# Reordering of the Vector-engine work per Runge-Kutta stage, and of the Pool engine's bias add, in a semaphore-ordered RK4 recurrence

A Trainium2 kernel in raw Bass, reviewed for correctness before it was run.

## The reference

~~~python
import numpy as np
import jax
import jax.numpy as jnp
def _softmax(x, axis=-1):
    return jax.nn.softmax(x, axis=axis)
def _gelu(x):
    return jax.nn.gelu(x, approximate=True)
def _silu(x):
    return jax.nn.silu(x)
def _sigmoid(x):
    return jax.nn.sigmoid(x)
def _layernorm(x, axis=-1, eps=1e-05):
    m = jnp.mean(x, axis=axis, keepdims=True)
    v = jnp.var(x, axis=axis, keepdims=True)
    return (x - m) / jnp.sqrt(v + eps)
def _scatter_add(tgt, idx, src, axis=0):
    return tgt.at[idx].add(src)
def _segment_sum(src, seg, n):
    return jax.ops.segment_sum(src, seg, n)
kernel_name = 'mk_cond_resid_d1_seqx_r4_2e2794'
def setup_inputs(seed: int=0):
    np.random.seed(seed)
    _w = jnp.asarray
    def _rec_inputs():
        import jax
        import jax.numpy as jnp
        _rk = jax.random.key(seed)
        x = 8.748e-05 + 1 * jax.random.normal(jax.random.fold_in(_rk, 1), (16, 256, 512), jnp.float32)
        _lenS = 256 - jax.random.randint(jax.random.fold_in(_rk, 7), (16,), 0, max(1, 256 // 4) + 1, jnp.int32)
        _lenS2 = 256 - jax.random.randint(jax.random.fold_in(_rk, 8), (16,), 0, max(1, 256 // 4) + 1, jnp.int32)
        cond_2048 = -9.80646e-05 + 1.00041 * jax.random.normal(jax.random.fold_in(_rk, 11), (16, 512), jnp.float32)
        return (x, cond_2048)
    x, cond_2048 = _rec_inputs()
    def _L0_cond_setup():
        import jax, jax.numpy as jnp
        import numpy as np
        DT = 0.01
        EPSILON = 0.08
        ALPHA = 0.7
        BETA = 0.8
        CLAMP = 20.0
        B, T, N = (64, 128, 512)
        def _derivative(q, p, drive, coupling, bias):
            i_couple = jnp.tanh(q) @ coupling.T
            dq = q - q ** 3 / 3.0 - p + drive + i_couple + bias
            dp = EPSILON * (q + ALPHA - BETA * p)
            return (dq, dp)
        def _rk4_step(q, p, drive, coupling, bias):
            dq1, dp1 = _derivative(q, p, drive, coupling, bias)
            dq2, dp2 = _derivative(q + 0.5 * DT * dq1, p + 0.5 * DT * dp1, drive, coupling, bias)
            dq3, dp3 = _derivative(q + 0.5 * DT * dq2, p + 0.5 * DT * dp2, drive, coupling, bias)
            dq4, dp4 = _derivative(q + DT * dq3, p + DT * dp3, drive, coupling, bias)
            q_next = q + DT / 6.0 * (dq1 + 2 * dq2 + 2 * dq3 + dq4)
            p_next = p + DT / 6.0 * (dp1 + 2 * dp2 + 2 * dp3 + dp4)
            q_next = jnp.clip(q_next, -CLAMP, CLAMP)
            p_next = jnp.clip(p_next, -CLAMP, CLAMP)
            return (q_next, p_next)
        key = jax.random.key(seed)
        k1, k2, k3, k4 = jax.random.split(key, 4)
        return {'q0': jax.random.normal(k1, (B, N), dtype=jnp.float32), 'p0': jax.random.normal(k2, (B, N), dtype=jnp.float32), 'input_drive_seq': jax.random.normal(k3, (B, T, N), dtype=jnp.float32), 'coupling': jax.random.normal(k4, (N, N), dtype=jnp.float32) * 0.01, 'bias': jnp.zeros((N,), dtype=jnp.float32)}
    _L0_cond_all = _L0_cond_setup()
    _L0_cond_in = {k: v for k, v in _L0_cond_all.items() if k in ('coupling', 'bias')}
    del _L0_cond_all
    return {'x': x, 'cond_2048': cond_2048, 'L0_cond_coupling': _L0_cond_in['coupling'], 'L0_cond_bias': _L0_cond_in['bias']}
def reference(x, cond_2048, L0_cond_coupling, L0_cond_bias):
    import jax
    import jax.numpy as jnp
    def _L0_cond_ref(q0, p0, input_drive_seq, coupling, bias):
        import jax, jax.numpy as jnp
        import numpy as np
        DT = 0.01
        EPSILON = 0.08
        ALPHA = 0.7
        BETA = 0.8
        CLAMP = 20.0
        B, T, N = (64, 128, 512)
        def _derivative(q, p, drive, coupling, bias):
            i_couple = jnp.tanh(q) @ coupling.T
            dq = q - q ** 3 / 3.0 - p + drive + i_couple + bias
            dp = EPSILON * (q + ALPHA - BETA * p)
            return (dq, dp)
        def _rk4_step(q, p, drive, coupling, bias):
            dq1, dp1 = _derivative(q, p, drive, coupling, bias)
            dq2, dp2 = _derivative(q + 0.5 * DT * dq1, p + 0.5 * DT * dp1, drive, coupling, bias)
            dq3, dp3 = _derivative(q + 0.5 * DT * dq2, p + 0.5 * DT * dp2, drive, coupling, bias)
            dq4, dp4 = _derivative(q + DT * dq3, p + DT * dp3, drive, coupling, bias)
            q_next = q + DT / 6.0 * (dq1 + 2 * dq2 + 2 * dq3 + dq4)
            p_next = p + DT / 6.0 * (dp1 + 2 * dp2 + 2 * dp3 + dp4)
            q_next = jnp.clip(q_next, -CLAMP, CLAMP)
            p_next = jnp.clip(p_next, -CLAMP, CLAMP)
            return (q_next, p_next)
        drive_tbn = jnp.swapaxes(input_drive_seq, 0, 1)
        def scan_fn(carry, drive):
            q, p = carry
            q, p = _rk4_step(q, p, drive, coupling, bias)
            return ((q, p), q)
        (_, _), q_trace_tbn = jax.lax.scan(scan_fn, (q0, p0), drive_tbn)
        return jnp.swapaxes(q_trace_tbn, 0, 1)
    x = x + _L0_cond_ref(cond_2048, cond_2048, x, L0_cond_coupling, L0_cond_bias)
    return x
_drawn_inputs = setup_inputs
def setup_inputs(seed=0):
    import zlib
    import numpy as np
    out = dict(_drawn_inputs(seed))
    spreads = {'L0_cond_bias': (0.0, 0.1)}
    factors = {}
    for name, (base, spread) in spreads.items():
        noise = np.random.default_rng([zlib.crc32(name.encode()), seed]).standard_normal(out[name].shape)
        drawn = base * np.exp(spread * noise) if base else spread * noise
        out[name] = jnp.asarray(drawn.astype(out[name].dtype))
    for name, factor in factors.items():
        out[name] = (out[name] * factor).astype(out[name].dtype)
    return out
~~~

## The kernel before

This version passed the check below.

~~~python
import concourse.bass as bass
from concourse import mybir
from contextlib import ExitStack
fp32 = mybir.dt.float32
fp16 = mybir.dt.float16
u32 = mybir.dt.uint32
ALU = mybir.AluOpType
ACT = mybir.ActivationFunctionType
AX = mybir.AxisListType
DT, EPSILON, ALPHA, BETA, CLAMP = 0.01, 0.08, 0.7, 0.8, 20.0
LO = 2048.0
H3 = [0.5 * DT, DT, DT / 6]
H_OF = [0, 0, 1, 2]
G_TIMES = [H3[m] / H3[0] for m in H_OF]
ONE_THIRD, TWO_THIRDS = 11184810 / 2.0 ** 25, 11184811 / 2.0 ** 24
def build(nc, x, cond, coupling, bias, out):
    B, T, N = x.shape
    P = 128
    J = N // P
    F = J * B
    K = 4
    CH = 8
    NCH = T // CH
    ROWS = B * CH
    SG = K * CH
    JJ = P // ROWS
    YJ = J // JJ
    x_chunks = x.rearrange("b (c t) n -> c b t n", t=CH)
    out_chunks = out.rearrange("b (c t) (h jj n) -> c jj b t h n", t=CH, jj=JJ, n=P)
    ctx = ExitStack()
    with ctx:
        def sb(name, shape, dt=fp32):
            return ctx.enter_context(nc.sbuf_tensor(name, shape, dt))
        def bank(name):
            return ctx.enter_context(nc.psum_tensor(name, [P, 512], fp32))
        def sem(name):
            return ctx.enter_context(nc.semaphore(name))
        ident = sb("ident", [P, P])
        c_nat = sb("c_nat", [P, J, N])
        w_scaled = sb("w_scaled", [P, N])
        w_rest = sb("w_rest", [P, N])
        w_hi = sb("w_hi", [P, J, N], fp16)
        w_lo = sb("w_lo", [P, J, N], fp16)
        c_top = sb("c_top", [P, 4])
        inv_s = sb("inv_s", [P, 1])
        s_up = sb("s_up", [P, 1])
        scales = sb("scales", [P, 4])
        bounds = sb("bounds", [P, 2])
        cond_nat = sb("cond_nat", [B, N])
        bias_nat = sb("bias_nat", [J, P])
        bias3 = sb("bias3", [P, 3, F])
        x_nat = sb("x_nat", [ROWS, N])
        x_t = sb("x_t", [P, CH, F])
        x3 = sb("x3", [P, 3, F])
        drive3 = sb("drive3", [P, 3, F])
        y_t = sb("y_t", [P, F * CH])
        y_nat = sb("y_nat", [P, YJ, P])
        q_in = sb("q_in", [P, K, F])
        q0 = sb("q0", [P, F])
        p_in = sb("p_in", [P, K, F])
        p_new = sb("p_new", [P, F])
        t_hilo = sb("t_hilo", [P, J, 2, B], fp16)
        t_full = sb("t_full", [P, F])
        spare = sb("spare", [P, 16])
        t_lo_top = sb("t_lo_top", [P, 2])
        q_sq = sb("q_sq", [P, F])
        cubic = sb("cubic", [P, F])
        q_drive = sb("q_drive", [P, 2, F])
        base = sb("base", [P, K, F])
        pre = sb("pre", [P, K, F])
        part = sb("part", [P, F])
        leak = sb("leak", [P, K, F])
        alpha3 = sb("alpha3", [P, 3, F])
        p_off = sb("p_off", [P, 2, F])
        base_last = sb("base_last", [P, F])
        slope0 = sb("slope0", [P, F])
        dq = sb("dq", [P, F])
        dq_third = sb("dq_third", [P, F])
        q_middle = sb("q_middle", [P, F])
        q_last = sb("q_last", [P, F])
        thirds = sb("thirds", [P, F])
        pool_spare = sb("pool_spare", [P, CH])
        leak_twice = sb("leak_twice", [P, 2, F])
        leak_sum = sb("leak_sum", [P, 4, F])
        q_true = sb("q_true", [P, F])
        g_banks = [bank(f"g_ps{i}") for i in range(4)]
        g_ps = [[g_banks[2 * odd + h][:, 0:F].rearrange("p (j part b) -> p j part b", j=J // 2, part=2)
                 for h in range(2)] for odd in range(2)]
        wt_ps = g_banks[0:2]
        x_ps = bank("x_ps")[:, 0:F * CH]
        y_ps = bank("y_ps")[:, 0:YJ * P].rearrange("p (h n) -> p h n", n=P)
        setup_ps = bank("setup_ps")[:, 0:F + J]
        ident_zeroed, ident_ready = sem("ident_zeroed"), sem("ident_ready")
        coupling_in, cond_in, bias_in = sem("coupling_in"), sem("cond_in"), sem("bias_in")
        top_of_rows, top_of_all, setup_chain = sem("top_of_rows"), sem("top_of_all"), sem("setup_chain")
        weights_turned, weights_taken = sem("weights_turned"), sem("weights_taken")
        setup_turned, bias_ready, scales_ready = sem("setup_turned"), sem("bias_ready"), sem("scales_ready")
        x_in, x_turned = sem("x_in"), sem("x_turned")
        y_turned, y_out_ready, y_stored = sem("y_turned"), sem("y_out_ready"), sem("y_stored")
        x_next, drive_ready, q_clipped, p_clipped = sem("x_next"), sem("drive_ready"), sem("q_clipped"), sem("p_clipped")
        p_off_ready, q_drive_ready, q_unscaled = sem("p_off_ready"), sem("q_drive_ready"), sem("q_unscaled")
        y_done, sum_chain, q_middle_ready, leaks_summed = (sem("y_done"), sem("sum_chain"), sem("q_middle_ready"),
                                                         sem("leaks_summed"))
        base_ready, base0_ready, slope_ready, p_summed = sem("base_ready"), sem("base0_ready"), sem("slope_ready"), sem("p_summed")
        leak_ready, sq_ready, cubic_ready, pre_ready = (sem("leak_ready"), sem("sq_ready"), sem("cubic_ready"),
                                                        sem("pre_ready"))
        q_ready, th_hi, th_full, th_lo = ([sem(f"{name}{h}") for h in range(2)]
                                          for name in ("q_ready", "th_hi", "th_full", "th_lo"))
        coupled, part_ready = ([sem(f"{name}{h}") for h in range(2)] for name in ("coupled", "part_ready"))
        HJ, HF = J // 2, F // 2
        def half(t, h):
            return t[:, h * HF:(h + 1) * HF].rearrange("p (j b) -> p j b", j=HJ)
        def over_chunks(eng, body):
            body(0, True, False)
            with eng.Fori(1, NCH - 1) as i:
                body(i, False, False)
            body(NCH - 1, False, True)
        block = ctx.enter_context(nc.Block())
        @block.sync
        def _(sp):
            sp.dma_start(c_nat[:, :, :], coupling.rearrange("(j p) m -> p j m", p=P)).then_inc(coupling_in, 16)
            sp.dma_start(cond_nat[:, :], cond).then_inc(cond_in, 16)
            sp.dma_start(bias_nat[:, :], bias.rearrange("(j p) -> j p", p=P)).then_inc(bias_in, 16)
            sp.dma_start(x_nat[:, :], x_chunks[0]).then_inc(x_in, 16)
            def chunk(i, first, last):
                if not last:
                    sp.wait_ge(x_turned, i + 1)
                if not first:
                    store(i - 1)
                    sp.wait_ge(y_stored, 16 * JJ * i)
                if not last:
                    sp.dma_start(x_nat[:, :], x_chunks[i + 1]).then_inc(x_in, 16)
            def store(c):
                sp.wait_ge(y_out_ready, c + 1)
                for jj in range(JJ):
                    sp.dma_start(out_chunks[c, jj], y_nat[jj * ROWS:(jj + 1) * ROWS, :, :]).then_inc(y_stored, 16)
            over_chunks(sp, chunk)
            store(NCH - 1)
            sp.wait_ge(y_stored, 16 * JJ * NCH)
        @block.tensor
        def _(pe):
            pe.wait_ge(ident_ready, 1)
            pe.wait_ge(cond_in, 16)
            for j in range(J):
                pe.transpose(setup_ps[:, j * B:(j + 1) * B], cond_nat[:, j * P:(j + 1) * P], ident[0:B, 0:B])
            pe.wait_ge(bias_in, 16)
            pe.transpose(setup_ps[:, F:F + J], bias_nat[:, :], ident[0:J, 0:J]).then_inc(setup_turned, 1)
            pe.wait_ge(coupling_in, 16)
            for k in range(J):
                if k >= 2:
                    pe.wait_ge(weights_taken, k - 1)
                for j in range(J):
                    last = pe.transpose(wt_ps[k % 2][:, j * P:(j + 1) * P], c_nat[:, j, k * P:(k + 1) * P], ident[:, :])
                last.then_inc(weights_turned, 1)
            def turn_x(c):
                for j in range(J):
                    last = pe.transpose(x_ps[:, j * ROWS:(j + 1) * ROWS], x_nat[:, j * P:(j + 1) * P],
                                        ident[0:ROWS, 0:ROWS])
                last.then_inc(x_turned, 1)
            def turn_y(c):
                pe.wait_ge(y_done, CH * (c + 1))
                for h in range(YJ):
                    last = pe.transpose(y_ps[:, h, :], y_t[:, h * P:(h + 1) * P], ident[:, :])
                last.then_inc(y_turned, 1)
            pe.wait_ge(x_in, 16)
            turn_x(0)
            pe.wait_ge(weights_taken, J)
            def block_products(odd, j, k, w, out_cols, t_cols, start=False, stop=False):
                return pe.matmul(g_ps[odd][j // HJ][:, j % HJ, out_cols, :], w[:, k, j * P:(j + 1) * P], t_hilo[:, k, t_cols, :],
                                 start=start, stop=stop, skip_group_check=True)
            def couple(n, odd, x_load=None):
                for h in range(2):
                    pe.wait_ge(th_hi[h], n + 1)
                    for j in range(J):
                        for k in range(h * HJ, (h + 1) * HJ):
                            block_products(odd, j, k, w_lo, 1, 0, start=(j % HJ == 0 and k == 0))
                for h in range(2):
                    pe.wait_ge(th_lo[h], n + 1)
                    for jh in range(2):
                        if jh == 1 and h == 0 and x_load is not None:
                            pe.wait_ge(x_in, 16 * (x_load + 1))
                        for j in range(jh * HJ, (jh + 1) * HJ):
                            for k in range(h * HJ, (h + 1) * HJ):
                                last = block_products(odd, j, k, w_hi, slice(0, 2), slice(0, 2), stop=(k == J - 1))
                        if h == 1:
                            last.then_inc(coupled[jh], 1)
            def chunk(i, first, last):
                for s in range(CH):
                    for k in range(K):
                        if s == CH - 1 and k == 1 and not last:
                            couple(SG * i + K * s + k, k % 2, x_load=i + 1)
                        else:
                            couple(SG * i + K * s + k, k % 2)
                        if s == 0 and k == 2 and not first:
                            turn_y(i - 1)
                        if s == CH - 1 and k == 1 and not last:
                            turn_x(i + 1)
            over_chunks(pe, chunk)
            turn_y(NCH - 1)
        @block.scalar
        def _(act):
            act.preload_act_table(ACT.Tanh)
            act.wait_ge(scales_ready, 1)
            scale_regs = []
            for m in range(4):
                reg = act.alloc_register(f"scale{m}")
                act.reg_load(reg, scales[0:1, m:m + 1].bitcast(u32))
                scale_regs.append(reg)
            one_over_s, s_h = scale_regs[0], scale_regs[1:]
            def take_x(step, s):
                src = x_ps[:, s:F * CH:CH]
                act.copy(x_t[:, s, :], src)
                for m in range(3):
                    last = act.activation(x3[:, m, :], src, ACT.Copy, scale=s_h[m])
                last.then_inc(x_next, 1)
            act.wait_ge(x_turned, 1)
            take_x(0, 0)
            def tanh_parts(n, k, step):
                for h in range(2):
                    act.wait_ge(q_ready[h], n + 1)
                    act.activation(t_hilo[:, h * HJ:(h + 1) * HJ, 0, :], half(q_in[:, k, :], h), ACT.Tanh,
                                   scale=one_over_s).then_inc(th_hi[h], 1)
                    act.activation(t_full[:, h * HF:(h + 1) * HF], q_in[:, k, h * HF:(h + 1) * HF], ACT.Tanh,
                                   scale=one_over_s).then_inc(th_full[h], 1)
                if k == 0:
                    act.wait_ge(q_clipped, step + 1)
                act.activation(q_sq[:, :], q0[:, :] if k == 0 else q_in[:, k, :], ACT.Square,
                               scale=one_over_s).then_inc(sq_ready, 1)
                if k == 0:
                    act.activation(q_true[:, :], q0[:, :], ACT.Copy, scale=one_over_s).then_inc(q_unscaled, 1)
            def chunk(i, first, last):
                for s in range(CH):
                    for k in range(K):
                        step = CH * i + s
                        tanh_parts(SG * i + K * s + k, k, step)
                        if k == 2 and not (last and s == CH - 1):
                            act.wait_ge(drive_ready, step + 1)
                            if s == CH - 1:
                                act.wait_ge(x_turned, i + 2)
                            take_x(step + 1, (s + 1) % CH)
                        if s == 0 and k == 3 and not first:
                            take_y(i - 1)
            def take_y(c):
                act.wait_ge(y_turned, c + 1)
                act.copy(y_nat[:, :, :], y_ps[:, :, :]).then_inc(y_out_ready, 1)
            over_chunks(act, chunk)
            act.wait_ge(y_stored, 16 * JJ * (NCH - 1))
            act.wait_ge(q_clipped, T + 1)
            act.activation(q_true[:, :], q0[:, :], ACT.Copy, scale=one_over_s).then_inc(q_unscaled, 1)
            take_y(NCH - 1)
        LINKS = 7
        @block.gpsimd
        def _(pool):
            nc.gpsimd.memset(ident[:, :], 0.0).then_inc(ident_zeroed, 1)
            pool.wait_ge(ident_zeroed, 1)
            nc.gpsimd.affine_select(out=ident[:, :], in_=ident[:, :], compare_op=ALU.not_equal, fill=1.0, base=0,
                                    pattern=[[-1, P]], channel_multiplier=1).then_inc(ident_ready, 1)
            pool.wait_ge(top_of_rows, 1)
            nc.gpsimd.partition_all_reduce(c_top[:, 3:4], c_top[:, 2:3], P, bass.bass_isa.ReduceOp.max).then_inc(top_of_all, 1)
            pool.wait_ge(bias_ready, 1)
            def add_bias(step):
                pool.wait_ge(x_next, step + 1)
                pool.tensor_tensor(drive3[:, :, :], x3[:, :, :], bias3[:, :, :], ALU.add).then_inc(drive_ready, 1)
            add_bias(0)
            def finish_step(step, s):
                pool.wait_ge(q_unscaled, step + 2)
                pool.tensor_tensor(y_t[:, s:F * CH:CH], q_true[:, :], x_t[:, s, :], ALU.add).then_inc(y_done, 1)
            def chunk(i, first, last):
                for s in range(CH):
                    step = CH * i + s
                    n = SG * i + K * s
                    links = [0]
                    def link(ins):
                        links[0] += 1
                        ins.then_inc(sum_chain, 1)
                        return LINKS * step + links[0]
                    def add(dst, a, b):
                        return pool.tensor_tensor(dst, a, b, ALU.add)
                    def less(dst, a, b):
                        return pool.tensor_tensor(dst, a, b, ALU.subtract)
                    pool.wait_ge(p_clipped, step + 1)
                    add(p_off[:, :, :], p_in[:, 0, :].unsqueeze(1).broadcast_to([P, 2, F]),
                        alpha3[:, 0:2, :]).then_inc(p_off_ready, 1)
                    pool.wait_ge(q_clipped, step + 1)
                    pool.wait_ge(drive_ready, step + 1)
                    add(q_drive[:, :, :], drive3[:, 0:2, :],
                        q0[:, :].unsqueeze(1).broadcast_to([P, 2, F])).then_inc(q_drive_ready, 1)
                    pool.wait_ge(leak_ready, n + 1)
                    link(add(leak_sum[:, 0, :], leak[:, 0, :], alpha3[:, 2, :]))
                    if not (first and s == 0):
                        finish_step(step - 1, (s - 1) % CH)
                    pool.wait_ge(leak_ready, n + 2)
                    moved = link(less(dq[:, :], q_in[:, 1, :], q0[:, :]))
                    twice = link(add(leak_twice[:, 0, :], leak[:, 1, :], leak[:, 1, :]))
                    pool.wait_ge(sum_chain, moved)
                    third = link(pool.tensor_tensor(dq_third[:, :], dq[:, :], thirds[:, :], ALU.mult))
                    pool.wait_ge(sum_chain, twice)
                    link(add(leak_sum[:, 1, :], leak_twice[:, 0, :], leak_sum[:, 0, :]))
                    pool.wait_ge(sum_chain, third)
                    add(q_middle[:, :], dq_third[:, :], drive3[:, 2, :]).then_inc(q_middle_ready, 1)
                    pool.wait_ge(leak_ready, n + 3)
                    twice = link(add(leak_twice[:, 1, :], leak[:, 2, :], leak[:, 2, :]))
                    pool.wait_ge(sum_chain, twice)
                    twice = link(add(leak_sum[:, 2, :], leak_twice[:, 1, :], leak_sum[:, 1, :]))
                    pool.wait_ge(leak_ready, n + 4)
                    pool.wait_ge(sum_chain, twice)
                    add(leak_sum[:, 3, :], leak[:, 3, :], leak_sum[:, 2, :]).then_inc(leaks_summed, 1)
                    if not (last and s == CH - 1):
                        add_bias(step + 1)
                        pool.wait_ge(p_summed, step + 1)
                        add(pool_spare[:, s:s + 1], bounds[:, 0:1], bounds[:, 1:2])
                        pool.tensor_scalar(p_in[:, 0, :], p_new[:, :], bounds[:, 0:1], bounds[:, 1:2], ALU.min,
                                           ALU.max).then_inc(p_clipped, 1)
                    assert links[0] == LINKS
            over_chunks(pool, chunk)
            finish_step(T - 1, CH - 1)
        @block.vector
        def _(dve):
            links = [0]
            def link(ins):
                links[0] += 1
                ins.then_inc(setup_chain, 1)
                dve.wait_ge(setup_chain, links[0])
            dve.wait_ge(coupling_in, 16)
            link(dve.tensor_reduce(c_top[:, 0:1], c_nat[:, :, :], AX.XY, ALU.max))
            link(dve.tensor_reduce(c_top[:, 1:2], c_nat[:, :, :], AX.XY, ALU.min))
            dve.scalar_tensor_tensor(c_top[:, 2:3], c_top[:, 1:2], -1.0, c_top[:, 0:1], ALU.mult,
                                     ALU.max).then_inc(top_of_rows, 1)
            dve.wait_ge(top_of_all, 1)
            link(dve.tensor_scalar(inv_s[:, :], c_top[:, 3:4], H3[0], 2.0 ** -60, ALU.mult, ALU.max))
            link(dve.tensor_scalar(s_up[:, :].bitcast(u32), inv_s[:, :].bitcast(u32), 0x7F800000, None, ALU.bitwise_and))
            link(dve.tensor_scalar(inv_s[:, :], s_up[:, :], 2.0 ** -14, None, ALU.mult))
            link(dve.reciprocal(s_up[:, :], inv_s[:, :]))
            for m in range(3):
                link(dve.tensor_scalar(scales[:, 1 + m:2 + m], s_up[:, :], H3[m], None, ALU.mult))
            link(dve.tensor_scalar(bounds[:, 0:1], s_up[:, :], CLAMP, None, ALU.mult))
            link(dve.tensor_scalar(bounds[:, 1:2], s_up[:, :], -CLAMP, None, ALU.mult))
            dve.tensor_copy(scales[:, 0:1], inv_s[:, :]).then_inc(scales_ready, 1)
            dve.wait_ge(setup_turned, 1)
            for m in range(3):
                bias_cols = setup_ps[:, F:F + J].unsqueeze(2).broadcast_to([P, J, B])
                link(dve.tensor_scalar(bias3[:, m, :].rearrange("p (j b) -> p j b", j=J), bias_cols, scales[:, 1 + m:2 + m], None,
                                       ALU.mult))
            for m, a in enumerate((H3[0] * EPSILON * ALPHA, H3[1] * EPSILON * ALPHA, 6 * ALPHA)):
                link(dve.memset(part[:, :], a))
                link(dve.tensor_scalar(alpha3[:, m, :], part[:, :], s_up[:, 0:1], None, ALU.mult))
            link(dve.memset(thirds[:, :], 1.0 / 3.0))
            dve.tensor_scalar(p_in[:, 0, :], setup_ps[:, 0:F], s_up[:, 0:1], None, ALU.mult).then_inc(p_clipped, 1)
            dve.tensor_scalar(q_in[:, 0, :], setup_ps[:, 0:F], s_up[:, 0:1], None, ALU.mult).then_inc(bias_ready, 1)
            for k in range(J):
                dve.wait_ge(weights_turned, k + 1)
                link(dve.tensor_scalar(w_scaled[:, :], wt_ps[k % 2][:, :], H3[0], s_up[:, 0:1], ALU.mult, ALU.mult))
                link(dve.tensor_copy(w_hi[:, k, :], w_scaled[:, :]))
                link(dve.scalar_tensor_tensor(w_rest[:, :], w_hi[:, k, :], -1.0, w_scaled[:, :], ALU.mult, ALU.add))
                dve.tensor_scalar(w_lo[:, k, :], w_rest[:, :], LO, None, ALU.mult).then_inc(weights_taken, 1)
                dve.wait_ge(weights_taken, k + 1)
            for h in range(2):
                dve.sem_inc(q_ready[h], 1)
            SPARES = 16
            spares = [0]
            def clip_q(n):
                dve.wait_ge(q_ready[1], n + 1)
                dve.tensor_scalar(q0[:, :], q_in[:, 0, :], bounds[:, 0:1], bounds[:, 1:2], ALU.min,
                                  ALU.max).then_inc(q_clipped, 1)
            def split_tanh(n, h):
                carry(th_full[h], n)
                dve.tensor_tensor_reduce(t_hilo[:, h * HJ:(h + 1) * HJ, 1, :], half(t_full, h),
                                         t_hilo[:, h * HJ:(h + 1) * HJ, 0, :], LO, 0.0, ALU.subtract, ALU.max,
                                         t_lo_top[:, h:h + 1]).then_inc(th_lo[h], 1)
            def take_leak(k, q):
                dve.scalar_tensor_tensor(leak[:, k, :], p_in[:, k, :], -BETA, q, ALU.mult,
                                         ALU.add).then_inc(leak_ready, 1)
            def next_p(k):
                return dve.scalar_tensor_tensor(p_in[:, k + 1, :], leak[:, k, :], H3[H_OF[k]] * EPSILON,
                                                p_off[:, H_OF[k], :], ALU.mult, ALU.add)
            def less_p(k):
                on = q_last[:, :] if k == 3 else q_drive[:, H_OF[k], :]
                ins = dve.scalar_tensor_tensor(base[:, k, :], p_in[:, k, :], -H3[H_OF[k]], on, ALU.mult, ALU.add)
                if k == K - 1:
                    ins.then_inc(base_ready, 1)
            def carry(semaphore, n):
                dve.wait_ge(semaphore, n + 1)
                spares[0] = (spares[0] + 1) % SPARES
                dve.memset(spare[:, spares[0]:spares[0] + 1], 0.0)
            def take_cubic(n, q):
                dve.wait_ge(sq_ready, n + 1)
                dve.scalar_tensor_tensor(cubic[:, :], q_sq[:, :], -3.0, q, ALU.add, ALU.mult).then_inc(cubic_ready, 1)
            def take_pre(k, base_k):
                dve.scalar_tensor_tensor(pre[:, k, :], cubic[:, :], -H3[H_OF[k]] / 3.0, base_k, ALU.mult,
                                         ALU.add).then_inc(pre_ready, 1)
            def ahead(n, k, step):
                if k == 0:
                    clip_q(n)
                    carry(drive_ready, step)
                    dve.wait_ge(p_clipped, step + 1)
                    dve.scalar_tensor_tensor(slope0[:, :], p_in[:, 0, :], -H3[0], drive3[:, 0, :], ALU.mult,
                                             ALU.add).then_inc(slope_ready, 1)
                    split_tanh(n, 0)
                    split_tanh(n, 1)
                    take_cubic(n, q0[:, :])
                    dve.wait_ge(slope_ready, step + 1)
                    dve.tensor_tensor(base[:, 0, :], slope0[:, :], q0[:, :], ALU.add).then_inc(base0_ready, 1)
                    take_leak(k, q0[:, :])
                    dve.wait_ge(base0_ready, step + 1)
                    take_pre(k, base[:, k, :])
                    dve.wait_ge(p_off_ready, step + 1)
                    dve.wait_ge(leak_ready, n + 1)
                    next_p(k)
                elif k < K - 1:
                    if k == 1:
                        dve.wait_ge(q_drive_ready, step + 1)
                    less_p(k)
                    dve.wait_ge(q_ready[1], n + 1)
                    take_leak(k, q_in[:, k, :])
                    if k == 2:
                        dve.wait_ge(q_middle_ready, step + 1)
                        dve.scalar_tensor_tensor(q_last[:, :], q_in[:, 2, :], TWO_THIRDS, q_middle[:, :], ALU.mult, ALU.add)
                    split_tanh(n, 0)
                    split_tanh(n, 1)
                    take_cubic(n, q_in[:, k, :])
                    dve.wait_ge(leak_ready, n + 1)
                    next_p(k)
                    dve.wait_ge(cubic_ready, n + 1)
                    take_pre(k, base[:, k, :])
                else:
                    less_p(k)
                    dve.wait_ge(q_ready[1], n + 1)
                    take_leak(k, q_in[:, k, :])
                    dve.wait_ge(base_ready, step + 1)
                    dve.scalar_tensor_tensor(base_last[:, :], q_in[:, 3, :], ONE_THIRD, base[:, 3, :], ALU.mult,
                                             ALU.add)
                    split_tanh(n, 0)
                    split_tanh(n, 1)
                    take_cubic(n, q_in[:, k, :])
                    dve.wait_ge(leaks_summed, step + 1)
                    dve.scalar_tensor_tensor(p_new[:, :], leak_sum[:, 3, :], DT * EPSILON / 6.0, p_in[:, 0, :],
                                             ALU.mult, ALU.add).then_inc(p_summed, 1)
                    dve.wait_ge(cubic_ready, n + 1)
                    take_pre(k, base_last[:, :])
            def close(n, k):
                for h in range(2):
                    if h == 0:
                        carry(pre_ready, n)
                    dve.wait_ge(coupled[h], n + 1)
                    dve.scalar_tensor_tensor(half(part, h), g_ps[k % 2][h][:, :, 1, :], G_TIMES[k] / LO,
                                             half(pre[:, k, :], h), ALU.mult, ALU.add).then_inc(part_ready[h], 1)
                for h in range(2):
                    dve.wait_ge(part_ready[h], n + 1)
                    dve.scalar_tensor_tensor(half(q_in[:, (k + 1) % K, :], h), g_ps[k % 2][h][:, :, 0, :], G_TIMES[k],
                                             half(part, h), ALU.mult, ALU.add).then_inc(q_ready[h], 1)
            ahead(0, 0, 0)
            def chunk(i, first, last):
                for s in range(CH):
                    for k in range(K):
                        n = SG * i + K * s + k
                        step = CH * i + s
                        close(n, k)
                        if k < K - 1:
                            ahead(n + 1, k + 1, step)
                        elif not (last and s == CH - 1):
                            ahead(n + 1, 0, step + 1)
            over_chunks(dve, chunk)
            clip_q(K * T)
_INS = ["x", "cond_2048", "L0_cond_coupling", "L0_cond_bias"]
def kernel(**inputs):
    import numpy as _np
    import concourse.bacc as _bacc
    from concourse import mybir as _mybir
    from concourse.bass_utils import run_bass_kernel_spmd as _run
    nc = _bacc.Bacc("TRN2", target_bir_lowering=False, num_devices=1)
    arrays, args = {}, []
    for name in _INS:
        a = _np.ascontiguousarray(inputs[name])
        arrays[f"in_{name}"] = a
        args.append(nc.dram_tensor(f"in_{name}", a.shape, _mybir.dt.from_np(a.dtype), kind="ExternalInput").ap())
    shape = tuple(inputs["x"].shape)
    args.append(nc.dram_tensor("out_0", shape, _mybir.dt.float32, kind="ExternalOutput").ap())
    build(nc, *args)
    r = _run(nc, [arrays], core_ids=[0])
    return r.results[0]["out_0"]
~~~

## The change

The change shortens the critical path of each RK4 step. In stage 0, `base[:, 0, :]` is computed between the two tanh splits, and the prediction of `p_in[:, 1, :]` is deferred until stage 0 has been closed, with a new semaphore `p1_ready` ordering it against its first reader. Stage 1 gets its own branch, in which the leak is taken between the two tanh splits. On Pool, the next step's drive is prepared before the last leak arrives, so that `p_clipped` follows `p_summed` without a bias add in the way.

~~~diff
--- before.py
+++ after.py
@@ -100,9 +100,9 @@
         x_next, drive_ready, q_clipped, p_clipped = sem("x_next"), sem("drive_ready"), sem("q_clipped"), sem("p_clipped")
         p_off_ready, q_drive_ready, q_unscaled = sem("p_off_ready"), sem("q_drive_ready"), sem("q_unscaled")
         y_done, sum_chain, q_middle_ready, leaks_summed = (sem("y_done"), sem("sum_chain"), sem("q_middle_ready"),
                                                          sem("leaks_summed"))
-        base_ready, base0_ready, slope_ready, p_summed = sem("base_ready"), sem("base0_ready"), sem("slope_ready"), sem("p_summed")
+        base_ready, p1_ready, slope_ready, p_summed = sem("base_ready"), sem("p1_ready"), sem("slope_ready"), sem("p_summed")
         leak_ready, sq_ready, cubic_ready, pre_ready = (sem("leak_ready"), sem("sq_ready"), sem("cubic_ready"),
                                                         sem("pre_ready"))
         q_ready, th_hi, th_full, th_lo = ([sem(f"{name}{h}") for h in range(2)]
                                           for name in ("q_ready", "th_hi", "th_full", "th_lo"))
@@ -301,13 +301,14 @@
                     pool.wait_ge(leak_ready, n + 3)
                     twice = link(add(leak_twice[:, 1, :], leak[:, 2, :], leak[:, 2, :]))
                     pool.wait_ge(sum_chain, twice)
                     twice = link(add(leak_sum[:, 2, :], leak_twice[:, 1, :], leak_sum[:, 1, :]))
+                    if not (last and s == CH - 1):
+                        add_bias(step + 1)
                     pool.wait_ge(leak_ready, n + 4)
                     pool.wait_ge(sum_chain, twice)
                     add(leak_sum[:, 3, :], leak[:, 3, :], leak_sum[:, 2, :]).then_inc(leaks_summed, 1)
                     if not (last and s == CH - 1):
-                        add_bias(step + 1)
                         pool.wait_ge(p_summed, step + 1)
                         add(pool_spare[:, s:s + 1], bounds[:, 0:1], bounds[:, 1:2])
                         pool.tensor_scalar(p_in[:, 0, :], p_new[:, :], bounds[:, 0:1], bounds[:, 1:2], ALU.min,
                                            ALU.max).then_inc(p_clipped, 1)
@@ -370,10 +371,12 @@
             def take_leak(k, q):
                 dve.scalar_tensor_tensor(leak[:, k, :], p_in[:, k, :], -BETA, q, ALU.mult,
                                          ALU.add).then_inc(leak_ready, 1)
             def next_p(k):
-                return dve.scalar_tensor_tensor(p_in[:, k + 1, :], leak[:, k, :], H3[H_OF[k]] * EPSILON,
-                                                p_off[:, H_OF[k], :], ALU.mult, ALU.add)
+                ins = dve.scalar_tensor_tensor(p_in[:, k + 1, :], leak[:, k, :], H3[H_OF[k]] * EPSILON,
+                                               p_off[:, H_OF[k], :], ALU.mult, ALU.add)
+                if k == 0:
+                    ins.then_inc(p1_ready, 1)
             def less_p(k):
                 on = q_last[:, :] if k == 3 else q_drive[:, H_OF[k], :]
                 ins = dve.scalar_tensor_tensor(base[:, k, :], p_in[:, k, :], -H3[H_OF[k]], on, ALU.mult, ALU.add)
                 if k == K - 1:
@@ -395,27 +398,37 @@
                     dve.wait_ge(p_clipped, step + 1)
                     dve.scalar_tensor_tensor(slope0[:, :], p_in[:, 0, :], -H3[0], drive3[:, 0, :], ALU.mult,
                                              ALU.add).then_inc(slope_ready, 1)
                     split_tanh(n, 0)
+                    dve.wait_ge(slope_ready, step + 1)
+                    dve.tensor_tensor(base[:, 0, :], slope0[:, :], q0[:, :], ALU.add)
                     split_tanh(n, 1)
                     take_cubic(n, q0[:, :])
-                    dve.wait_ge(slope_ready, step + 1)
-                    dve.tensor_tensor(base[:, 0, :], slope0[:, :], q0[:, :], ALU.add).then_inc(base0_ready, 1)
+                    dve.wait_ge(p_off_ready, step + 1)
                     take_leak(k, q0[:, :])
-                    dve.wait_ge(base0_ready, step + 1)
+                    dve.wait_ge(cubic_ready, n + 1)
                     take_pre(k, base[:, k, :])
-                    dve.wait_ge(p_off_ready, step + 1)
+                elif k == 1:
+                    carry(q_drive_ready, step)
+                    dve.wait_ge(leak_ready, n)
+                    next_p(0)
+                    dve.wait_ge(p1_ready, step + 1)
+                    less_p(k)
+                    split_tanh(n, 0)
+                    dve.wait_ge(q_ready[1], n + 1)
+                    take_leak(k, q_in[:, k, :])
+                    split_tanh(n, 1)
+                    take_cubic(n, q_in[:, k, :])
                     dve.wait_ge(leak_ready, n + 1)
                     next_p(k)
-                elif k < K - 1:
-                    if k == 1:
-                        dve.wait_ge(q_drive_ready, step + 1)
+                    dve.wait_ge(cubic_ready, n + 1)
+                    take_pre(k, base[:, k, :])
+                elif k == 2:
                     less_p(k)
                     dve.wait_ge(q_ready[1], n + 1)
                     take_leak(k, q_in[:, k, :])
-                    if k == 2:
-                        dve.wait_ge(q_middle_ready, step + 1)
-                        dve.scalar_tensor_tensor(q_last[:, :], q_in[:, 2, :], TWO_THIRDS, q_middle[:, :], ALU.mult, ALU.add)
+                    dve.wait_ge(q_middle_ready, step + 1)
+                    dve.scalar_tensor_tensor(q_last[:, :], q_in[:, 2, :], TWO_THIRDS, q_middle[:, :], ALU.mult, ALU.add)
                     split_tanh(n, 0)
                     split_tanh(n, 1)
                     take_cubic(n, q_in[:, k, :])
                     dve.wait_ge(leak_ready, n + 1)
~~~

## The check

The check is the build for the chip, then a run in the instruction-level simulator with its race detector on. The run must end, and the outputs must be finite and agree with the reference within bounds. The ways it can end:

A. it passes
B. a data race: two accesses to the same memory (SBUF, PSUM or DRAM) that nothing orders, a PSUM bank conflict among them
C. a semaphore race: a wait that different increments can meet, or an increment or clear that is not ordered with a wait and can change what the wait sees
D. deadlock or hang: instructions wait on each other for ever, whether the build finds the cycle, the simulator stops, or the run times out
E. NaN or inf turns up in an output or on the way
F. wrong values: finite, but they differ from the reference by more than the check allows
G. a read of memory that was never written or still holds another tile's data, or an access out of bounds
H. the build refuses the kernel: no space, an operand or instruction that the hardware rules do not allow, or a check of the builder such as low-precision accumulation
I. the chip stops the program with an error

## The review, before the run

The arithmetic is unchanged: same operands, constants and roundings. The risk lies in ordering and counts.

**Deferred `next_p(0)` (DVE).**
- It reads `leak[:, 0, :]` under `dve.wait_ge(leak_ready, n)`. In the k == 1 branch n = 4·step+1, and stage 0's leak is increment 4·step+1, so the value is exact.
- It reads `p_off`. `dve.wait_ge(p_off_ready, step + 1)` stands earlier in DVE order, before `take_leak(0)`.
- It writes `p_in[:, 1, :]`. `less_p(1)` waits on `p1_ready` at step+1, and `take_leak(1)` follows that. `next_p(0)` runs once per step, so the count is exact in all 256 steps, peeled chunks included.
- Pool overwrites `p_off` only after its own `p_clipped`. That follows `p_summed`, which DVE raises after every `next_p` of the step.

**`base[:, 0, :]` without its own semaphore.** The write waits on `slope_ready`, and `slope0` follows `clip_q` on DVE, so `q0` is complete too. `take_pre(0)` waits on `cubic_ready`, raised by a later DVE instruction. Stages 1 and 2 already ordered `less_p`'s write against `take_pre` this way in the passing version.

**Stage 1 order.**
- `split_tanh(n, 0)` now precedes the `q_ready[1]` wait. It touches only `t_full`, `t_hilo`, `t_lo_top` and a `spare` column, under `th_full[0]`.
- PE's reads of the previous `t_hilo` ended before `close`, which waited on both `coupled` semaphores.
- `take_leak(1)` still follows `q_ready[1]`, so Pool's read of `q_in[:, 1, :]` after `leak_ready` n+2 still sees both halves.
- `take_cubic(1)` overwrites `cubic` long after `take_pre(0)`, with the `pre_ready` wait between them.

**Earlier `add_bias(step + 1)` (Pool): the place that deserves the least trust.** It overwrites `drive3`.
- DVE's `slope0` read is covered, because Pool has already waited on `leak_ready` n+3.
- Pool's own `q_middle` read of `drive3[:, 2, :]` used to be ordered through DVE as well: `q_middle_ready`, then stage 3's leak, then `leak_ready` n+4. That path no longer precedes the write.
- What remains is Pool order. `leak_twice[:, 1, :]` is issued after `q_middle`, and Pool waits on its `sum_chain` value (6 within the step) before `add_bias`. In-order completion on one engine closes it, and the elementwise operation keeps each core on its own partitions.
- `x3` and `x_t` are safe: ACT refills `x3` only after `drive_ready`, and the `x_t` slot being refilled was last read several steps earlier.

**Deadlock.** `leaks_summed(step)` now also depends on `x_next` reaching step+2.
- ACT raises it in `take_x` at k == 2, after `drive_ready` step+1, which the previous step's `add_bias` supplied.
- At s == 7 ACT also needs `x_turned` i+2. PE raises that after the k == 1 products, and it needs only `x_in`.
- None of these waits on `leaks_summed` or on stage 3, so there is no cycle.
- The final step skips both `add_bias` and `take_x`.

**Semaphore counts.**
- `LINKS` is still 7, since `add_bias` is not linked.
- `drive_ready` gets one increment per step. It cannot run past ACT's wait, because the next increment needs the `x_next` that ACT raises after it.
- `base0_ready` has no remaining user, and `p1_ready` takes its place, so the semaphore total is unchanged.

**`spare` columns.** Carries per step rise from 13 to 14, so a chunk uses 112, a multiple of 16. A column therefore returns after 16 carries even across the `Fori` back edge, with many waits in between.

**Remaining checks.** `next_p` no longer returns its instruction, and no caller used the result. No shape, dtype, allocation or PSUM access changes. Every stage's `pre`, `base` and `p_in` slice is written before its first read, so no NaN fill is exposed. The k == 2 and k == 3 branches keep their instruction sequence.

Chances: A 89%, B 5%, C 1%, D 2%, E 0.5%, F 1%, G 0.5%, H 1%, I 0%.

Forecast: A

## The result

The version passed the check.

## Which parts matter

Each of these was run through the same check:

- the change without its part at lines 415 to 417 (from `if k == 2:`) of the kernel before: passed the check

## Why

The run ended, the race detector was silent and the values agreed. The kernel before passed too, so only the moved work needs an explanation.

**`next_p(0)`, now in stage 1 (DVE).** It reads stage 0's leak. In that branch n is 4·step + 1, so `dve.wait_ge(leak_ready, n)` asks for exactly the increment of stage 0's `take_leak`.
- A wait for n + 1 would ask for stage 1's leak. Its `take_leak` stands later in the same DVE queue, so the waiter would come before its own holder and DVE would stop (not run).
- The read of `p_off` follows `dve.wait_ge(p_off_ready, step + 1)`. The later `carry(q_drive_ready, step)` covers it as well if Pool completes in order, because Pool writes `q_drive` after `p_off`. That wait may therefore not be needed on its own (not run).
- The result `p_in[:, 1, :]` goes to `less_p(1)` directly after `dve.wait_ge(p1_ready, step + 1)`. Without that wait the two would be a same-engine write and read with nothing between them (not run). The Trainium skill's page "VectorE: DVE Perf Modes" says such a pair is not safe.

**`base[:, 0, :]` without its own semaphore.** Its write waits for `slope_ready`, and its reader `take_pre(0)` waits for `cubic_ready` at n + 1. `take_cubic` stands after the `base` write in the same queue, so its completion also covers that write. The kernel before already ordered `less_p` against `take_pre` this way in stages 1 and 2.

**The earlier `add_bias(step + 1)` (Pool).** It overwrites `drive3`, which has three earlier uses in the step.
- DVE's `slope0` read comes before stage 0's `take_leak`, and Pool has already waited for `leak_ready` n + 3.
- Pool's `q_drive` read comes before all the links of the step.
- Pool's `q_middle` read of `drive3[:, 2, :]` used to be ordered twice, by a round trip through DVE that ended at `leak_ready` n + 4 and by Pool's own links. The links remain: `leak_twice[:, 1, :]`, the sixth link of the step, is issued after `q_middle`, and Pool waits for that link before `add_bias`.

Had `add_bias` stood before the `q_middle` add, that add would have come after the write of the next step's drive, so it would have used the wrong drive or raced with the write (not run).

**No cycle through the new dependence.** `leaks_summed` now waits behind `x_next` at step + 2. ACT raises it in `take_x` at k == 2, before its stage 3 tanh work. DVE's wait for `leaks_summed` comes later, in stage 3. `take_x` needs `drive_ready` step + 1, which `add_bias(step)` gave in the previous step (before the loop for step 0), and at s == 7 also `x_turned` i + 2, which PE raises after the k == 1 products.

If `take_x` were moved into the next step's stage 0, Pool would wait at `add_bias` for ACT. ACT would wait for the `q_ready` of `close(n, 3)`, and that call stands behind DVE's `leaks_summed` wait (not run).

**Not settled.** The one run with a part left out restores `if k == 2:` inside a branch that is already `elif k == 2:`. It builds the same instructions, so its pass says nothing about any wait. No run takes `p1_ready`, the new place of `add_bias` or a single wait out of the new version, and none shows a time, so whether the step became shorter is open.

## On a chip

No run on a chip is shown. The Trainium skill's page "GPSIMD Engine Reference" says that consecutive Pool instructions are no barrier between its cores; by the code, `q_middle` and `add_bias` are elementwise over the same partitions, so each core meets only its own data, and a Pool operation that crosses partitions would not have that cover. The gain in time is also open.

## The review in hindsight

The forecast was right. The deciding step was the one on `drive3`: the review noticed that the old path from `q_middle` through DVE to `leak_ready` n + 4 no longer precedes the write. It then looked for what remained and found the sixth `sum_chain` link, issued after `q_middle` and waited for before `add_bias`.

The deadlock step was as useful. It saw that `leaks_summed` had gained a dependence on `x_next` and followed that back through `take_x`, `drive_ready` and `x_turned` without meeting stage 3. The count for `leak_ready` (n = 4·step + 1) was also worked with numbers.

Among the details left out: the `p_off` read is covered a second time by `carry(q_drive_ready, step)`, since Pool adds `q_drive` after `p_off`. This does not change the result.

## What to carry to other kernels

When an instruction moves earlier past a wait, list every ordering that wait gave, including indirect ones through another engine, and find for each what still stands between the old reader and the new write. When a producer is placed behind a new wait, follow that wait back to its raiser and check that nothing on the way needs the producer's own result. When a same-engine result is deferred, check that a wait which covers its completion stands between it and its first reader, since the Trainium skill's page "VectorE: DVE Perf Modes" says program order alone does not make that read safe. A left-out part that builds the same instructions is no evidence about the rest.
